# A change to a kernel

A Trainium2 kernel in raw Bass. Each change is traced through the code before it is run; then its result is given, and at the end why.

## The inputs

From the reference program:

~~~python
kernel_name = 'mk_macaron_d1_jaxref_r4_6fc6ba'
~~~

The reference program's inputs, by name, type and shape:

~~~text
L0_attn_x: float32 [16, 512, 256]
L0_attn_q_w1: float32 [256, 256]
L0_attn_q_b1: float32 [256]
L0_attn_q_w2: float32 [256, 256]
L0_attn_q_b2: float32 [256]
L0_attn_k_w1: float32 [256, 256]
L0_attn_k_b1: float32 [256]
L0_attn_k_w2: float32 [256, 256]
L0_attn_k_b2: float32 [256]
L0_attn_v_w: float32 [256, 256]
L0_attn_v_b: float32 [256]
L0_attn_g_w: float32 [256, 256]
L0_attn_g_b: float32 [256]
L0_attn_p_w: float32 [256, 256]
L0_attn_p_b: float32 [256]
L0_ffn_router_weight: float32 [16, 256]
L0_ffn_e_bias: float32 [16]
L0_ffn_gate_w: float32 [16, 128, 256]
L0_ffn_up_w: float32 [16, 128, 256]
L0_ffn_down_w: float32 [16, 256, 128]
L0_ffn_sh_gate_w: float32 [256, 256]
L0_ffn_sh_up_w: float32 [256, 256]
L0_ffn_sh_down_w: float32 [256, 256]
~~~

## The kernel

This version passes the check below. Parts that the changes do not touch are left out, as marked.

~~~python
from collections import Counter
from contextlib import ExitStack
import concourse.bass as bass
from concourse import mybir
ALU = mybir.AluOpType
ACT = mybir.ActivationFunctionType
F32 = mybir.dt.float32
F16 = mybir.dt.float16
I32 = mybir.dt.int32
U32 = mybir.dt.uint32
AX_X = mybir.AxisListType.X
P = 128
SEQS, TOK, D = 16, 512, 256
TT = TOK // P
KT = D // P
HEADS, HD = 16, 16
ATT_SCALE = HD ** -0.5
E, TOPK, GROUPS, TOPG = 16, 4, 4, 2
EG = E // GROUPS
SHARED = 2
NE = E + SHARED
ROUTE_SCALE = 2.5
HALF = 0.5
LN_EPS = 1e-5
J16 = 16
Q32 = TOK // J16
W_SCALE = 64.0
INV_W = 1.0 / W_SCALE
SENTINEL = -1.0e38
MARK = 1.0e38
PADS = 8 - TOPK
SMALL = 16 * 5
ROWS = 16 * 4
K1, Q1, V, G = range(4)
K2, Q2 = range(2)
SLOT = 256
ROW = 2 * D
CHUNKS = (5, 6, 5)
NC = len(CHUNKS)
RING_X = 3
RING_W = 8
RING_S = 3
RING_F = 1
LATE, FILL = 1.5, 1.2
RING_P = 3
RING_Y = 8
RING_H = 3
GATES, DOWNS, SIDES = 2, 1, 4
SWITCH = 1.3
ROUTE_STEPS = 27
ROUTED_AT, BASE_AT, IDX_AT = 16, 18, 21
MIX_STEPS = 4
TABLE_STEPS = 12
CONSTS = 29
def stages():
    out, tile = [], 0
    for ffn in range(2):
        first = SEQS * ffn
        for n in CHUNKS:
            tiles = (n * TOK * TOPK + E * (SLOT - 1)) // SLOT
            tiles += tiles % 2
            out.append(dict(routings=range(first, first + n), region=n * TOK + SLOT, tile=tile, tiles=tiles))
            first, tile = first + n, tile + tiles
    return out
class Plan:
    WEIGHT = dict(
        SP=dict(wload=0.5, load=0.5, store=0.5, zero_rows=1.0, tails=6.0, xload=2.6, ystore=0.5),
        PE=dict(turn_w=0.9, small=0.4, turnR=1.2, logits=0.9, rank=0.4, turn_tab=0.5, gate=1.6, up=1.6, down=0.95,
                turnA=1.2, proj=3.0, second=4.0, gproj=1.6, kv=2.5, z=0.6, apply=2.2, regroup=1.2, out=6.0),
        ACT=dict(small_hi=0.6, w_hi=0.6, w_copy=0.6, norm=2.1, normA=2.1, xs_hi=1.05, xtf_hi=1.03, xtf_lo=1.03, sigmoid=0.9,
                 silu=0.62, yev=0.62, xta_hi=1.2, gelu=2.0, absolute=1.05, exp=2.1, ln=2.1, gate_gelu=1.9, ot=1.6),
        POOL=dict(rootR=1.7, rootA=1.7, scatter=5.1, gather=5.1),
        DVE=dict(small_lo=0.6, w_lo=0.69, group_p=0.5, stats=1.85, xs_lo=1.25, scores=0.8, groups=1.85, experts=2.3,
                 slots=1.5, weights=2.2, table_cols=3.7, table=0.3, prod=0.7, shared_sum=0.7, combine=3.3,
                 statsA=1.85, xta_lo=1.4, add_bias=1.4, gate_bias=0.7, finish=1.25,
                 kv_mask=0.45, mix=3.0, gate_out=1.45, residual=1.4))
    MOVES = dict(wload=0.8, load=1.6, store=1.6, zero_rows=14.0, tails=6.0, xload=2.9, ystore=0.85, scatter=1.7, gather=1.7)
    TABLE = dict(sigmoid=("exp", "gelu", "silu"), silu=("silu",), gelu=("gelu",), gate_gelu=("gelu",), exp=("exp",), ln=("ln",))
    RANK = dict(down=0, silu=0, yev=0, prod=0, rootR=0, rootA=0)
    EARLY = ("stats", "norm", "xs_hi", "xs_lo", "turnR", "xtf_hi", "xtf_lo", "logits", "sigmoid", "scores", "groups",
             "experts", "rank", "slots", "weights")
    TAKES = dict(turnA=2, proj=2, second=2, gproj=1, kv=1, z=1, apply=2, regroup=2, out=2, turnR=2, logits=1,
                 rank=1, turn_w=1, small=1, turn_tab=1)
    GIVES = dict(xta_lo=("turnA", ("xta_lo_done",) * 2, lambda k, b: 2 * k + b + 1),
                 gelu=("proj", ("gelu_done",) * 2, lambda k, b: 2 * k + b + 1),
                 add_bias=("second", ("kq_biased",) * 2, lambda k, b: 2 * k + b + 1),
                 gate_bias=("gproj", ("gate_biased",), lambda k, b: k + 1),
                 kv_mask=("kv", ("kv_masked",), lambda k, b: k + 1),
                 mix=("z", ("mix_step",), lambda k, b: MIX_STEPS * k + 1),
                 gate_out=("apply", ("og_done",) * 2, lambda k, b: TT * k + 2 * b + 2),
                 residual=("out", ("x2_done",) * 2, lambda k, b: 2 * k + b + 1),
                 xtf_lo=("turnR", ("xtf_hi_done", "xtf_lo_done"), lambda k, b: k + 1),
                 sigmoid=("logits", ("scores_done",), lambda k, b: k + 1),
                 slots=("rank", ("route_step",), lambda k, b: ROUTE_STEPS * k + BASE_AT),
                 w_lo=("turn_w", ("w_lo_done",), lambda k, b: k + 1),
                 w_copy=("turn_w", ("w_copied",), lambda k, b: k + 1),
                 small_lo=("small", ("rt_lo_done",), lambda k, b: k + 1),
                 table=("turn_tab", ("tab_done",), lambda k, b: k + 1))
    def __init__(self, split, n_ffn):
        self.engine = {name: e for e, pieces in self.WEIGHT.items() for name in pieces}
        self.weight = {name: w for pieces in self.WEIGHT.values() for name, w in pieces.items()}
        self.free = dict.fromkeys(self.WEIGHT, 0.0)
        self.moved, self.table = 0.0, None
        self.steps, self.count, self.order, self.ended = [], Counter(), {}, {}
        self.begin, self.missing, self.followers, self.open = {}, {}, {}, []
        self.idle = [(b, None, 0, 0.0) for b in range(SIDES)]
        self.banks, self.y_free, self.h_freed_by = {}, {}, {}
        self.rooms = [(i, 0.0) for i in range(RING_X)]
        self.stays, self.stay_count = {}, [0] * RING_X
        self.halves = [(i, None, 0.0) for i in range(2)]
        self.half_of, self.half_count = {}, [0, 0]
        self.units, self.unit_of_pair, self.evicts = [], {}, []
        self.next_pair = self.next_shared = 0
        self.unit_now = {}
        self.stage = stages()
        self.pairs = sum(st["tiles"] for st in self.stage) // 2
        self.split, self.n_weights, self.n_ffn = split, len(split), n_ffn
        self.lay_out()
        self.put_in_order()
    def nth(self, name, key):
        return self.order[name, key]
    def walk(self, pieces):
        for name, key in self.steps:
            if name in pieces:
                pieces[name](key)
    def stage_of(self, r):
        return next(q for q, st in enumerate(self.stage) if r in st["routings"])
    def stage_of_tile(self, t):
        return next(q for q, st in enumerate(self.stage) if st["tile"] <= t < st["tile"] + st["tiles"])
    def piece(self, name, key, *before):
        p = name, key
        self.begin[p], self.missing[p] = 0.0, 0
        for b in before:
            if b in self.ended:
                self.begin[p] = max(self.begin[p], self.ended[b])
            else:
                self.missing[p] += 1
                self.followers.setdefault(b, []).append(p)
        if not self.missing[p]:
            self.open.append(p)
    def happened(self, p, at):
        self.ended[p] = at
        for f in self.followers.pop(p, ()):
            self.begin[f] = max(self.begin[f], at)
            self.missing[f] -= 1
            if not self.missing[f]:
                self.open.append(f)
    def lay_out(self):
        piece = self.piece
        for n in range(self.n_weights):
            pw = n == self.n_weights - 1
            piece("wload", n, *[("next", "wload", n - 1)] * (n > 0), *[("turn_w", n - RING_W)] * (n >= RING_W))
            piece("turn_w", n, ("wload", n), *[("turn_w", n - 1)] * (n > 0), *[("group_p", n)] * pw)
            if self.split[n]:
                piece("w_hi", n, ("turn_w", n))
                piece("w_lo", n, ("w_hi", n))
            else:
                piece("w_copy", n, ("turn_w", n))
        piece("group_p", self.n_weights - 1, ("wload", self.n_weights - 1))
        piece("small", 0, ("turn_w", 2))
        piece("small_hi", 0, ("small", 0))
        piece("small_lo", 0, ("small_hi", 0))
        for i in range(NC):
            piece("zero_rows", i, ("wload", min(12 + 8 * i, self.n_weights - 1)))
        for r in range(2 * SEQS):
            self.route_pieces(r)
        for q in range(2 * NC):
            last = self.stage[q]["routings"][-1]
            piece("table_cols", q, ("weights", last))
            piece("turn_tab", q, ("table_cols", q))
            piece("table", q, ("turn_tab", q))
            for e in range(0, E, 4):
                piece("tails", (q, e), ("table_cols", q), ("zero_rows", 0), *[("next", "tails", (q, e - 4))] * (e > 0))
        for p in range(RING_P):
            self.xload_piece(p)
        for n in range(SEQS):
            self.attention_pieces(n)
            self.sum_pieces("C1", n, n)
            self.sum_pieces("C2", n, SEQS + n)
            piece("store", ("C2", n), ("combine", (SEQS + n, 1)))
        piece("gate", 0)
    def route_pieces(self, r):
        piece, was = self.piece, r > 0
        if r < SEQS:
            piece("load", ("R1", r), *[("next", "load", ("R1", r - 1))] * was)
        piece("stats", r, ("load", ("R1", r)) if r < SEQS else ("residual", r - SEQS), *[("norm", r - 1)] * was)
        piece("rootR", r, ("stats", r))
        piece("norm", r, ("rootR", r), *[("xs_lo", r - 1)] * was)
        piece("xs_hi", r, ("norm", r), *[("scatter", (r - RING_S, TT - 1)), ("turnR", r - RING_S)] * (r >= RING_S))
        piece("xs_lo", r, ("xs_hi", r))
        piece("turnR", r, ("xs_lo", r), *[("turnR", r - 1)] * was,
              *[("shared_up", r - RING_F), ("logits", r - RING_F)] * (r >= RING_F))
        piece("xtf_hi", r, ("turnR", r))
        piece("xtf_lo", r, ("turnR", r))
        piece("logits", r, ("xtf_hi", r), ("xtf_lo", r), ("small_lo", 0))
        piece("sigmoid", r, ("logits", r), *[("weights", r - 1)] * was)
        piece("scores", r, ("sigmoid", r))
        piece("groups", r, ("scores", r))
        piece("experts", r, ("groups", r))
        piece("rank", r, ("experts", r))
        q = self.stage_of(r)
        new = q > 0 and r == self.stage[q]["routings"][0]
        piece("slots", r, ("rank", r), *[("table_cols", q - 1)] * new)
        piece("weights", r, ("slots", r))
        for t in range(TT):
            piece("scatter", (r, t), ("slots", r), *[("next", "scatter", (r, t - 1) if t else (r - 1, TT - 1))] * (was or t > 0))
        piece("store", ("R", r), ("shared_sum", (r, 1)))
    def sum_pieces(self, kind, n, c):
        st = self.stage[self.stage_of(c)]
        self.piece("load", (kind, n), ("ystore", st["tile"] + st["tiles"] - 1), ("store", ("R", c)),
                   *[("next", "load", (kind, n - 1))] * (n > 0))
        for t in range(TT):
            self.piece("gather", (c, t), ("load", (kind, n)), *[("next", "gather", (c, t - 1))] * (t > 0))
        for b in range(2):
            self.piece("combine", (c, b), ("gather", (c, 2 * b + 1)), *[("combine", (c, 0))] * b)
    def attention_pieces(self, n):
        piece, was = self.piece, n > 0
        piece("statsA", n, ("combine", (n, 1)), *[("normA", n - 1)] * was)
        piece("rootA", n, ("statsA", n))
        piece("normA", n, ("rootA", n), *[("apply", n - 1)] * was)
        piece("turnA", n, ("normA", n), *[("gproj", (n - 1, 1))] * was)
        piece("xta_hi", n, ("turnA", n))
        piece("xta_lo", n, ("xta_hi", n))
        for i in range(3):
            piece("proj", (n, i), *([("proj", (n, i - 1))] if i else [("xta_lo", n), ("w_copy", self.n_weights - 1)]),
                  *[("second", (n - 1, i))] * (was and i < 2))
            piece("gelu", (n, i), ("proj", (n, i)))
        for i in range(2):
            piece("second", (n, i), ("gelu", (n, i)), *[("kv", n - 1)] * was, *[("second", (n, 0))] * i)
            piece("add_bias", (n, i), ("second", (n, i)))
            piece("absolute", (n, i), ("add_bias", (n, i)), *[("out" if i else "regroup", n - 1)] * was, *[("absolute", (n, 0))] * i)
            piece("finish", (n, i), ("ln", n), *[("finish", (n, 0))] * i)
            piece("gproj", (n, i), ("xta_lo", n), *[("gate_out", n - 1)] * was, *[("gproj", (n, 0))] * i)
            piece("gate_bias", (n, i), ("gproj", (n, i)))
        piece("exp", n, ("absolute", (n, 0)), ("absolute", (n, 1)))
        piece("ln", n, ("exp", n))
        piece("gate_gelu", n, ("gate_bias", (n, 0)), ("gate_bias", (n, 1)))
        piece("kv", n, ("finish", (n, 1)))
        piece("kv_mask", n, ("kv", n))
        piece("z", n, ("kv_mask", n))
        piece("mix", n, ("z", n))
        piece("apply", n, ("mix", n), ("gelu", (n, 2)), ("gate_gelu", n), ("finish", (n, 1)))
        piece("gate_out", n, ("apply", n))
        piece("regroup", n, ("gate_out", n))
        for b in range(2):
            piece("ot", (n, b), ("regroup", n), *[("ot", (n, 0))] * b)
        piece("out", n, ("ot", (n, 1)))
        piece("residual", n, ("out", n))
    def xload_piece(self, p):
        q = self.stage_of_tile(2 * p)
        last = self.stage[q]["routings"][-1]
        self.piece("xload", p, ("table", q), ("tails", (q, E - 4)), ("scatter", (last, TT - 1)), ("zero_rows", q % NC),
                   *[("next", "xload", p - 1)] * (p > 0))
    def unit_pieces(self, g, unit):
        piece, kind, i = self.piece, *unit[:2]
        freed = self.h_freed_by.get(g - RING_H)
        piece("silu", g, ("gate", g), *[freed] * (g >= RING_H))
        piece("up", g, ("gate", g), *[("prod", g - 1)] * (g > 0))
        piece("prod", g, ("up", g), ("silu", g))
        piece("gate", g + 1, ("up", g), *[("silu", g + 1 - GATES)] * (g + 1 >= GATES))
        if unit[0] == "shared" and unit[2] == 0:
            self.h_freed_by[g] = "down", (g + 1, 1)
            return
        self.h_freed_by[g] = "down", (g, 1)
        for b in range(2):
            before = self.evicts[-DOWNS:][:1] if len(self.evicts) >= DOWNS else []
            self.y_free[g, b] = before[0] if before else None
            piece("down", (g, b), ("prod", g), *before, *[("down", (g, 0))] * b)
            if kind == "pair":
                t = 2 * i + b
                piece("yev", t, ("down", (g, b)), *[("ystore", t - RING_Y)] * (t >= RING_Y), *[("next", "yev", t - 1)] * (t > 0))
                piece("ystore", t, ("yev", t), *[("next", "ystore", t - 1)] * (t > 0))
                self.evicts.append(("yev", t))
            else:
                piece("shared_sum", (i, b), ("down", (g, b)))
                self.evicts.append(("shared_sum", (i, b)))
    def unit_for(self, at):
        if self.units and self.units[-1][0] == "shared" and self.units[-1][2] == 0:
            return at, ("shared", self.units[-1][1], 1)
        best = None
        r, p = self.next_shared, self.next_pair
        if r < 2 * SEQS and ("xtf_lo", r) in self.ended and ("xtf_hi", r) in self.ended and ("w_copy", 2) in self.ended:
            best = max(at, self.ended["xtf_lo", r], self.ended["xtf_hi", r], self.ended["w_copy", 2]), ("shared", r, 0)
        if p < self.pairs and ("xload", p) in self.ended and ("w_copy", self.n_ffn - 1) in self.ended:
            start = max(at, self.ended["xload", p], self.ended["w_copy", self.n_ffn - 1])
            if best is None or start < best[0]:
                best = start, ("pair", p)
        return best
    def rank(self, p):
        name, key = p
        if name == "gate" or name == "up":
            unit = self.unit_now[key] if name == "gate" else self.units[key]
            return LATE if unit[0] == "shared" else FILL
        if name in self.EARLY and key < SEQS:
            return LATE
        return self.RANK.get(name, 1)
    def could_begin(self, p):
        name, key = p
        at = max(self.free[self.engine[name]], self.begin[p])
        if name in self.TABLE and self.table not in self.TABLE[name]:
            at += SWITCH
        if name in self.TAKES:
            n = self.TAKES[name]
            if len(self.idle) < n:
                return None
            return max([at] + [i[3] for i in self.idle[:n]])
        if name == "load":
            spare = 1 if key[0] == "R1" or ("load", ("R1", SEQS - 1)) in self.ended else 2
            return max(at, self.rooms[0][1]) if len(self.rooms) >= spare else None
        if name == "gather" and key[1] % 2 == 0:
            return max(at, self.halves[0][2]) if self.halves else None
        if name == "gate":
            best = self.unit_for(at)
            if best is None:
                return None
            at, self.unit_now[key] = best
        return at
    def put_in_order(self):
        while self.open:
            best = None
            for p in self.open:
                at = self.could_begin(p)
                if at is not None and (best is None or (at, self.rank(p)) < best[:2]):
                    best = at, self.rank(p), p
            if best is None:
                assert self.open == [("gate", len(self.units))], self.open
                break
            at, _, p = best
            self.open.remove(p)
            self.put(p, at)
        self.span = max(self.free.values())
        assert not any(self.missing.values()) and len(self.units) == self.pairs + 4 * SEQS
    def put(self, p, at):
        name, key = p
        k = self.order[p] = self.count[name]
# ... lines 336 to 338 left out
        if name == "down" and self.units[key[0]][0] == "shared":
            weight *= 2
        if name in self.TABLE and self.table not in self.TABLE[name]:
            self.table = self.TABLE[name][0]
# ... lines 343 to 350 left out
        if name == "ot":
            self.idle.append((self.banks["regroup", key[0]][key[1]][0], "ot_done", k + 1, landed))
# ... lines 353 to 370 left out
        if name == "gate":
# ... lines 372 to 380 left out
        self.happened(("next", *p), end)
        if name == "up":
# ... lines 383 to 387 left out
def macaron(nc, x, q_w1, q_b1, q_w2, q_b2, k_w1, k_b1, k_w2, k_b2, v_w, v_b, g_w, g_b, p_w, p_b,
            router_w, e_bias, gate_w, up_w, down_w, sh_gate_w, sh_up_w, sh_down_w, out):
    ctx = ExitStack()
    with ctx:
# ... lines 392 to 426 left out
        before = sb("before", [P, GROUPS, GROUPS])
        after = sb("after", [P, GROUPS, GROUPS])
# ... lines 429 to 455 left out
        second = sb("second", [P, TT * GROUPS])
# ... lines 457 to 483 left out
        tab = sb("tab", [P, NC, 2, tiles_max], I32)
# ... lines 485 to 490 left out
        gate = sb("gate", [P, TT, D])
        kqx = sb("kqx", [P, 2, TT, D])
        soft = sb("soft", [P, 2, TT * D])
        kv = sb("kv", [P, 2, P])
# ... lines 495 to 511 left out
        xd = [nc.dram_tensor(f"xd{i}", [n, ROW], F16) for i, n in enumerate(rows_of[:NC])]
        yd = [nc.dram_tensor(f"yd{i}", [n, D], U32) for i, n in enumerate(rows_of[:NC])]
# ... lines 514 to 558 left out
        spare_zeroed = [sem(f"spare_zeroed{i}") for i in range(NC)]
        tails_filled = sem("tails_filled")
# ... lines 561 to 653 left out
        def combined(engine, c):
            engine.wait_ge(comb_done, 8 * (nth("combine", (c, 1)) + 1))
        def slot_uses(t, ring):
            return [(t - i) // ring + 1 if t >= i else 0 for i in range(ring)]
        def unit_tiles(g):
            kind, i = plan.units[g][:2]
            return (2 * i, 2 * i + 1)
        def tab_of(p, column):
            q = plan.stage_of_tile(2 * p)
            i = 2 * p - stage[q]["tile"]
            return tab[0:1, q % NC, column, i:i + 2]
        def shared_over(r):
            return plan.units.index(("shared", r, 1)) + 1
        unit_of_pair = plan.unit_of_pair
        def quarters(n, b):
            for half in range(2):
                for j1 in range(2):
                    head = 8 * half + 4 * b
                    yield (side("regroup", n, b)[64 * half:64 * half + 64, :]
                           .rearrange("p (h j2 j1 q) -> p h j2 j1 q", h=4, j2=2, j1=2)[:, :, :, j1, :],
                           ot[64 * j1:64 * j1 + 64, :, head:head + 4, :].rearrange("p j2 h q -> p h j2 q"))
        last_route = [st["routings"][-1] for st in stage]
        @block.sync
        def _(sp):
            for i, b in enumerate((g_b, k_b2, q_b2)):
                sp.dma_start(row_bias[:, i, :], b.partition_broadcast(P)).then_inc(rows_loaded, 16)
            sp.dma_start(pb_row, p_b.rearrange("(o d) -> o d", o=1)).then_inc(rows_loaded, 16)
            def wload(n):
                if n >= RING_W:
                    sp.wait_ge(w_turned, n - RING_W + 1)
                kind, i = groups[n]
                for (a, b), src in weight_dmas(kind, i):
                    dst = staging[n % RING_W][:, a:b]
                    if len(src.shape) == 3:
                        dst = dst.rearrange("p (h i) -> p h i", h=src.shape[1])
                    if len(src.shape) == 4:
                        dst = dst.rearrange("p (e h i) -> p e h i", e=2, h=2)
                    sp.dma_start(dst, src).then_inc(w_loaded[n % RING_W], 16)
            def load(key):
                slot, before = stay = plan.stays[key]
                kind, n = key
                if before:
                    sp.wait_ge(xb_stored[slot], 16 * before)
                if kind == "R1":
                    src = xview[n]
                else:
                    r = n if kind == "C1" else SEQS + n
                    stay_stored(sp, stay_of(r))
                    src = rview[r]
                sp.dma_start(rows(stay), src).then_inc(xb_loaded[slot], 16)
            def store(key):
                kind, n = key
                if kind == "R":
                    stay, dst = stay_of(n), rview[n]
                    sp.wait_ge(shared_done, nth("shared_sum", (n, 1)) + 1)
                else:
                    stay, dst = plan.stays[key], oview[n]
                    combined(sp, SEQS + n)
                sp.dma_start(dst, rows(stay)).then_inc(xb_stored[stay[0]], 16)
            def zero_rows(i):
                block_of_zeros = yg[:, 0, 0].rearrange("p k d -> p (k d)").bitcast(F16)[:, 0:2 * ROW]
                if i == 0:
                    sp.wait_ge(consts_ready, CONSTS)
                    sp.dma_start(zeros[:, :].rearrange("(p j) c -> p (j c)", j=2), block_of_zeros).then_inc(zeros_stored, 16)
                spare = xd[i][E * stage[i]["region"]:rows_of[i], :]
                sp.dma_start(spare.rearrange("(p b j) c -> p b (j c)", b=E, j=2),
                             block_of_zeros.unsqueeze(1).broadcast_to([P, E, 2 * ROW])).then_inc(spare_zeroed[i], 16)
            def tails(key):
                q, e = key
                if e == 0:
                    sp.wait_ge(ends_done, q + 1)
                    if q == 0:
                        sp.wait_ge(zeros_stored, 16)
                _, rows4 = nc.values_load_multi_w_load_instructions(
                    ends[0:1, q, e:e + 4], engines=[mybir.EngineType.SP], min_val=0, max_val=E * stage[q]["region"] - SLOT,
                    skip_runtime_bounds_check_because="an expert's rows end within its region, a tile before the next one's")
                for row in rows4:
                    sp.dma_start(xd[q % NC][bass.ds(row, SLOT), :], zeros[:, :]).then_inc(tails_filled, 16)
            row_of = {}
            def xload(p):
                q = plan.stage_of_tile(2 * p)
                if 2 * p == stage[q]["tile"]:
                    sp.wait_ge(tab_done, q + 1)
                    sp.wait_ge(tails_filled, 16 * E * (q + 1))
                    sp.wait_ge(spare_zeroed[q % NC], 16)
                    for i, uses in enumerate(slot_uses(last_route[q], RING_S)):
                        sp.wait_ge(scattered[i], 256 * uses)
                if p >= RING_P:
                    sp.wait_ge(up_done, unit_of_pair[p - RING_P] + 1)
                _, found = nc.values_load_multi_w_load_instructions(
                    tab_of(p, 1), engines=[mybir.EngineType.SP], min_val=0, max_val=rows_of[q] - SLOT,
                    skip_runtime_bounds_check_because="the table holds first rows of whole tiles")
                for a in range(2):
                    row_of[2 * p + a] = found[a]
                    sp.dma_start(xtp[:, p % RING_P, :, a * SLOT:(a + 1) * SLOT], xd[q % NC][bass.ds(found[a], SLOT), :],
                                 transpose=True).then_inc(xp_loaded[p % RING_P], 16)
            def ystore(t):
                q = plan.stage_of_tile(t)
                sp.wait_ge(yev_done, t + 1)
                sp.dma_start(yd[q % NC][bass.ds(row_of.pop(t), SLOT), :].rearrange("(j p) c -> p j c", j=2),
                             ybuf[:, t % RING_Y].bitcast(U32)).then_inc(y_stored[t % RING_Y], 16)
            plan.walk(dict(wload=wload, load=load, store=store, zero_rows=zero_rows, tails=tails, xload=xload, ystore=ystore))
            for slot in range(RING_X):
                sp.wait_ge(xb_stored[slot], 16 * plan.stay_count[slot])
        @block.tensor
        def _(pe):
            def three(out_ap, pairs, more=False):
                n = len(pairs)
                for i, (a_hi, a_lo, b_hi, b_lo) in enumerate(pairs):
                    pe.matmul(out_ap, a_hi, b_hi, start=(i == 0), stop=False)
                    pe.matmul(out_ap, a_hi, b_lo, start=False, stop=False)
                    last = pe.matmul(out_ap, a_lo, b_hi, start=False, stop=(i == n - 1 and not more))
                return last
            def turn_w(n):
                if groups[n][0] == "pw":
                    pe.wait_ge(p_grouped, 2)
                else:
                    pe.wait_ge(w_loaded[n % RING_W], loads_of[n])
                side_is_free(pe, "turn_w", n)
                for b, src in enumerate(blocks_of(n)):
                    last = pe.transpose(side("turn_w", n)[:, b * P:(b + 1) * P], src, ident[:])
                last.then_inc(w_turned, 1)
            def small(_):
                pe.wait_ge(small_loaded, SMALL)
                side_is_free(pe, "small", 0)
                ps = side("small", 0)
                for k in range(KT):
                    pe.transpose(ps[:, k * E:(k + 1) * E], rstage[:, k * P:(k + 1) * P], ident[0:E, 0:E])
                pe.transpose(ps[:, KT * E:KT * E + 3 * KT], bstage, ident[0:3 * KT, 0:3 * KT]).then_inc(small_turned, 1)
            def turnR(r):
                pe.wait_ge(xs_hi_done, r + 1)
                pe.wait_ge(xs_lo_done, r + 1)
                for hl in range(2):
                    side_is_free(pe, "turnR", r, hl)
                    ps16 = side("turnR", r, hl)[:].bitcast(F16)
                    for k in range(KT):
                        for t in range(TT):
                            last = pe.transpose(ps16[:, k * TOK + t * P:k * TOK + (t + 1) * P],
                                                xs[:, r % RING_S, t, hl, k * P:(k + 1) * P], ident16[:])
                    last.then_inc(turnedR, 1)
            def logits(r):
                pe.wait_ge(xtf_hi_done, r + 1)
                pe.wait_ge(xtf_lo_done, r + 1)
                if r == 0:
                    pe.wait_ge(rt_lo_done, 1)
                side_is_free(pe, "logits", r)
                for t in range(TT):
                    c = slice(t * P, (t + 1) * P)
                    last = three(side("logits", r)[:, t * E:(t + 1) * E],
                                 [(xtf[:, r % RING_F, 0, k, c], xtf[:, r % RING_F, 1, k, c], rt_hi[:, k, :], rt_lo[:, k, :]) for k in range(KT)])
                last.then_inc(logits_done, 1)
            def rank(r):
                pe.wait_ge(route_step, ROUTE_STEPS * r + ROUTED_AT)
                side_is_free(pe, "rank", r)
                ps = side("rank", r)
                pe.matmul(ps[:, 0:(TT + 1) * E], earlier16[:], mask[:].rearrange("p t e -> p (t e)"), start=True, stop=False)
                for s in range(1, TT + 1):
                    last = pe.matmul(ps[:, s * E:(TT + 1) * E], ones16[:],
                                     mask[:, 0:TT + 1 - s].rearrange("p t e -> p (t e)"), start=False, stop=(s == TT))
                last.then_inc(rank_done, 1)
            def turn_tab(q):
                pe.wait_ge(table_step, TABLE_STEPS * (q + 1))
                side_is_free(pe, "turn_tab", q)
                ps = side("turn_tab", q)
                for c in range(2):
                    last = pe.transpose(ps[0:1, c * P:(c + 1) * P], t_cols[:, c:c + 1], ident[:])
                last.then_inc(tab_turned, 1)
            expert_of = {}
            def find_experts(p):
# ... lines 823 to 825 left out
                _, expert_of[p] = nc.values_load_multi_w_load_instructions(
                    tab_of(p, 0), engines=[mybir.EngineType.PE], min_val=0, max_val=E - 1,
                    skip_runtime_bounds_check_because="the table's experts are bounded to the last one")
# ... lines 829 to 834 left out
            def gate_or_up(g, m, ps):
                kind, i = plan.units[g][:2]
                if kind == "shared":
# ... lines 838 to 843 left out
                    for k in range(KT):
                        last = pe.matmul(ps[:], gu_lo[:, e, m, k], xtf[:, i % RING_F, 0, k], start=False, stop=(k == KT - 1))
                    return last
                for a in range(2):
# ... lines 848 to 852 left out
                    last = three(ps[:, c], [(w_of(gu_hi, e, m, k), w_of(gu_lo, e, m, k), xp[:, k], xp[:, KT + k])
                                            for k in range(KT)])
                return last
# ... lines 856 to 871 left out
            def up(g):
# ... lines 873 to 875 left out
            def down(key):
# ... lines 877 to 886 left out
                for j in range(2):
                    dst = down_ps[nth("down", key) % DOWNS][:, j * D:(j + 1) * D]
                    if kind == "pair":
# ... lines 890 to 892 left out
                        last = pe.matmul(dst, h[:, g % RING_H, c], w, start=True, stop=True)
                    else:
                        c = slice((2 * b + j) * P, (2 * b + j + 1) * P)
                        for s in range(SHARED):
                            last = pe.matmul(dst, h[:, (g - 1 + s) % RING_H, c], dn[:, E + s, :],
                                             start=(s == 0), stop=(s == SHARED - 1))
                last.then_inc(down_done, 1)
            def turnA(n):
# ... lines 901 to 903 left out
                for k in range(KT):
                    side_is_free(pe, "turnA", n, k)
                    for t in range(TT):
                        last = pe.transpose(side("turnA", n, k)[:, t * P:(t + 1) * P], xna[:, t, k * P:(k + 1) * P], ident[:])
                    last.then_inc(turnedA, 1)
            def proj(key):
# ... lines 910 to 915 left out
                for h in range(2):
                    side_is_free(pe, "proj", key, h)
                    o = slice(h * P, (h + 1) * P)
                    a = (K1, Q1, V)[i]
                    three(side("proj", key, h)[:], [(at_hi[:, a, k, o], at_lo[:, a, k, o], xta[:, 0, k], xta[:, 1, k])
                                                    for k in range(KT)]).then_inc(proj_done, 1)
            def second_(key):
# ... lines 923 to 926 left out
                for t in range(TT):
                    if t % 2 == 0:
                        side_is_free(pe, "second", key, t // 2)
                    dst = side("second", key, t // 2)[:, (t % 2) * D:(t % 2 + 1) * D]
                    for k in range(KT):
                        last = pe.matmul(dst, act32[:, i, k, t * P:(t + 1) * P], at2[:, (K2, Q2)[i], k],
                                         start=(k == 0), stop=(k == KT - 1))
                    if t % 2:
                        last.then_inc(kq2_done, 1)
            def gproj(key):
                n, b = key
                side_is_free(pe, "gproj", key)
                for t in (2 * b, 2 * b + 1):
                    c = slice(t * P, (t + 1) * P)
                    last = three(side("gproj", key)[:, (t % 2) * D:(t % 2 + 1) * D],
                                 [(xta[:, 0, k, c], xta[:, 1, k, c], at_hi[:, G, k], at_lo[:, G, k]) for k in range(KT)])
                last.then_inc(gproj_done, 1)
            def kv_(n):
                pe.wait_ge(kq_summed, 2 * n + 2)
                side_is_free(pe, "kv", n)
                for h in range(2):
                    c = slice(h * P, (h + 1) * P)
                    for t in range(TT):
                        last = pe.matmul(side("kv", n)[:, c], kqx[:, 0, t, c], kqx[:, 1, t, c], start=(t == 0), stop=(t == TT - 1))
                last.then_inc(kv_done, 1)
            def z(n):
                pe.wait_ge(kv_masked, n + 1)
                side_is_free(pe, "z", n)
                pe.matmul(side("z", n)[:, 0:D], ones[:], flat(kv[:]), start=True, stop=True).then_inc(z_done, 1)
            def apply(n):
                pe.wait_ge(mix_step, MIX_STEPS * (n + 1))
                pe.wait_ge(gelu_done, 6 * n + 6)
                for t in range(TT):
                    if t % 2 == 0:
                        side_is_free(pe, "apply", n, t // 2)
                    for h in range(2):
                        at = (t % 2) * D + h * P
                        last = pe.matmul(side("apply", n, t // 2)[:, at:at + P], act32[:, 2, h, t * P:(t + 1) * P], kvi[:, h],
                                         start=True, stop=True)
                    if t % 2:
                        last.then_inc(apply_done, 1)
            def regroup(n):
                pe.wait_ge(og_done, TT * n + TT)
                for hh in range(8):
                    if hh % 4 == 0:
                        side_is_free(pe, "regroup", n, hh // 4)
                    last = pe.transpose(side("regroup", n, hh // 4)[:, (hh % 4) * P:(hh % 4 + 1) * P],
                                        og[:, hh].rearrange("p h j n -> p (h j n)"), ident[:])
                    if hh % 4 == 3:
                        last.then_inc(regrouped, 1)
            def out_(n):
# ... lines 978 to 981 left out
                for t in range(TT):
# ... lines 983 to 989 left out
                    last = pe.matmul(dst, row0_16[:], pb_lo[:], start=False, stop=True)
                    if t % 2:
                        last.then_inc(project_done, 1)
            pe.wait_ge(consts_ready, CONSTS)
            plan.walk(dict(turn_w=turn_w, small=small, turnR=turnR, logits=logits, rank=rank, turn_tab=turn_tab,
                           gate=gate_, up=up, down=down, turnA=turnA, proj=proj, second=second_, gproj=gproj,
                           kv=kv_, z=z, apply=apply, regroup=regroup, out=out_))
        @block.scalar
        def _(act):
# ... lines 999 to 1002 left out
            def small_hi(_):
                ps = side("small", 0)
# ... lines 1005 to 1011 left out
            def w_hi(n):
                act.wait_ge(w_turned, n + 1)
                act.activation(resident(n)[0], side("turn_w", n)[:], ACT.Copy, scale=W_SCALE).then_inc(w_hi_done, 1)
            def w_copy(n):
                act.wait_ge(w_turned, n + 1)
                act.activation(resident(n)[0], side("turn_w", n)[:], ACT.Copy, scale=W_SCALE).then_inc(w_copied, 1)
# ... lines 1018 to 1037 left out
            def xtf_hi(r):
# ... lines 1039 to 1042 left out
                act.activation(flat(xtf[:, r % RING_F, 0]), side("turnR", r, 0)[:].bitcast(F16), ACT.Copy).then_inc(xtf_hi_done, 1)
            def xtf_lo(r):
# ... lines 1045 to 1048 left out
                act.activation(flat(xtf[:, r % RING_F, 1]), side("turnR", r, 1)[:].bitcast(F16), ACT.Copy).then_inc(xtf_lo_done, 1)
            def sigmoid(r):
# ... lines 1051 to 1053 left out
                act.activation(flat(scores[:]), side("logits", r)[:, 0:TT * E], ACT.Tanh,
# ... lines 1055 to 1060 left out
            def yev(t):
                k = nth("down", (unit_of_pair[t // 2], t % 2))
# ... lines 1063 to 1066 left out
            def xta_hi(n):
                for k in range(KT):
# ... lines 1069 to 1071 left out
                    act.activation(xta[:, 0, k].rearrange("p (j q) -> p j q", j=J16),
                                   side("turnA", n, k)[:].rearrange("p (q j) -> p j q", j=J16), ACT.Copy).then_inc(xta_hi_done, 1)
            def gelu(key):
                n, i = key
                for h in range(2):
# ... lines 1077 to 1081 left out
                    act.activation(act32[:, i, h], side("proj", key, h)[:], ACT.Gelu, scale=INV_W,
# ... lines 1083 to 1097 left out
            def gate_gelu(n):
                for b in range(2):
                    act.wait_ge(gate_biased, 2 * n + b + 1)
                    act.activation(gate[:, 2 * b:2 * b + 2], gate[:, 2 * b:2 * b + 2], ACT.Gelu).then_inc(gate_ready, 1)
# ... lines 1102 to 1108 left out
            plan.walk(dict(small_hi=small_hi, w_hi=w_hi, w_copy=w_copy, norm=norm, normA=normA, xs_hi=xs_hi, xtf_hi=xtf_hi,
# ... lines 1110 to 1112 left out
        def _(pool):
# ... lines 1114 to 1171 left out
            def scatter(key):
# ... lines 1173 to 1178 left out
                for k in range(TOPK):
                    pool.indirect_dma_start(
                        out=xd[q % NC][:, :], out_offset=bass.IndirectOffsetOnAxis(ap=idx[:, r % SEQS, t, k:k + 1], axis=0),
                        in_=xs[:, r % RING_S, t].rearrange("p h d -> p (h d)"), in_offset=None).then_inc(scattered[r % RING_S], 16)
            def gather(key):
# ... lines 1184 to 1191 left out
                for j in range(TOPK):
                    pool.indirect_dma_start(
                        out=yg[:, half, t % 2, j].bitcast(U32), out_offset=None, in_=yd[q % NC][:, :],
                        in_offset=bass.IndirectOffsetOnAxis(ap=idx[:, c % SEQS, t, j:j + 1], axis=0)
                        ).then_inc(gathered[2 * half + t % 2], 16)
            plan.walk(dict(rootR=rootR, rootA=rootA, scatter=scatter, gather=gather))
        @block.vector
        def _(dve):
            dve.wait_ge(consts_ready, CONSTS)
            def small_lo(_):
                dve.wait_ge(rt_hi_done, 1)
                dve.wait_ge(bias_turned, 1)
                dve.scalar_tensor_tensor(out=flat(rt_lo[:]), in0=side("small", 0)[:, 0:KT * E], scalar=W_SCALE, in1=flat(rt_hi[:]),
# ... lines 1205 to 1209 left out
            def w_lo(n):
                dve.wait_ge(w_hi_done, nth("w_hi", n) + 1)
                hi, lo = resident(n)
                dve.scalar_tensor_tensor(out=lo, in0=side("turn_w", n)[:], scalar=W_SCALE, in1=hi,
# ... lines 1214 to 1246 left out
            def xta_lo(n):
                for k in range(KT):
                    dve.wait_ge(xta_hi_done, 2 * n + k + 1)
                    src = side("turnA", n, k)[:].rearrange("p (q j) -> p j q", j=J16)
# ... lines 1251 to 1264 left out
            def groups_(r):
# ... lines 1266 to 1268 left out
                route_link(r, 5, dve.tensor_tensor(second[:], second_a[:], second_b[:], ALU.max))
                route_link(r, 6, dve.tensor_tensor(flat(gscore[:]), first[:], second[:], ALU.add))
# ... lines 1271 to 1295 left out
            def slots_(r):
# ... lines 1297 to 1301 left out
                ps = side("rank", r)
# ... lines 1303 to 1322 left out
            def table_cols(q):
# ... lines 1324 to 1346 left out
            def table(q):
                dve.wait_ge(tab_turned, q + 1)
                dve.tensor_copy(tab[0:1, q % NC], side("turn_tab", q)[0:1, 0:2 * P].rearrange("p (c i) -> p c i", c=2)[:, :, 0:tiles_max]
# ... lines 1350 to 1355 left out
            def shared_sum(key):
                r, b = key
                g = shared_over(r) - 1
                k = nth("down", (g, b))
# ... lines 1360 to 1382 left out
            def add_bias(key):
# ... lines 1384 to 1388 left out
                for b in range(2):
                    dve.wait_ge(kq2_done, 4 * n + 2 * i + b + 1)
                    unscale(side("second", key, b), kqx[:, i, 2 * b:2 * b + 2], 1 + i, kq_biased)
            def gate_bias(key):
# ... lines 1393 to 1396 left out
                unscale(side("gproj", key), gate[:, 2 * b:2 * b + 2], 0, gate_biased)
# ... lines 1398 to 1403 left out
            def kv_mask(n):
                dve.wait_ge(kv_done, n + 1)
                dve.tensor_tensor(kv[:], side("kv", n)[:, 0:D].rearrange("p (h m) -> p h m", h=2),
                                  blockmask[:].unsqueeze(1).broadcast_to([P, 2, P]), ALU.mult).then_inc(kv_masked, 1)
            def mix(n):
# ... lines 1409 to 1413 left out
                link(2, dve.scalar_tensor_tensor(out=kvi[:], in0=kv[:], scalar=ATT_SCALE,
# ... lines 1415 to 1419 left out
            def gate_out(n):
                dve.wait_ge(gate_ready, 2 * n + 2)
                dve.wait_ge(kq_summed, 2 * n + 2)
                for t in range(TT):
                    dve.wait_ge(apply_done, 2 * n + t // 2 + 1)
                    dve.tensor_tensor(og[:, :, :, t, :].rearrange("p a h n -> p h a n"),
                                      by_head(side("apply", n, t // 2)[:, (t % 2) * D:(t % 2 + 1) * D]), by_head(gate[:, t, :]),
# ... lines 1427 to 1434 left out
            plan.walk(dict(small_lo=small_lo, w_lo=w_lo, group_p=group_p, stats=stats, statsA=statsA, xs_lo=xs_lo, xta_lo=xta_lo,
                           scores=scores_, groups=groups_, experts=experts_, slots=slots_, weights=weights_,
                           table_cols=table_cols, table=table, prod=prod, shared_sum=shared_sum, combine=combine,
# ... lines 1438 to 1457 left out
~~~

## The check

Each version is built for the chip and then run in the instruction-level simulator with its race detector on. The run must end, and the outputs must be finite and agree with the reference within bounds. A version can fail by a data race, a semaphore race, a deadlock, NaN or inf, wrong values, a read of memory that it has not written, or a refusal by the build. The simulator fills memory that was never written with NaN and refuses most reads of bytes that still belong to an earlier tile.

## Change 1, to the kernel above

~~~diff
--- before.py
+++ after.py
@@ -160,8 +160,6 @@
         piece("small", 0, ("turn_w", 2))
         piece("small_hi", 0, ("small", 0))
         piece("small_lo", 0, ("small_hi", 0))
-        for i in range(NC):
-            piece("zero_rows", i, ("wload", min(12 + 8 * i, self.n_weights - 1)))
         for r in range(2 * SEQS):
             self.route_pieces(r)
         for q in range(2 * NC):
@@ -169,8 +167,6 @@
             piece("table_cols", q, ("weights", last))
             piece("turn_tab", q, ("table_cols", q))
             piece("table", q, ("turn_tab", q))
-            for e in range(0, E, 4):
-                piece("tails", (q, e), ("table_cols", q), ("zero_rows", 0), *[("next", "tails", (q, e - 4))] * (e > 0))
         for p in range(RING_P):
             self.xload_piece(p)
         for n in range(SEQS):
@@ -249,7 +245,7 @@
     def xload_piece(self, p):
         q = self.stage_of_tile(2 * p)
         last = self.stage[q]["routings"][-1]
-        self.piece("xload", p, ("table", q), ("tails", (q, E - 4)), ("scatter", (last, TT - 1)), ("zero_rows", q % NC),
+        self.piece("xload", p, ("table", q), ("scatter", (last, TT - 1)),
                    *[("next", "xload", p - 1)] * (p > 0))
     def unit_pieces(self, g, unit):
         piece, kind, i = self.piece, *unit[:2]
@@ -734,8 +730,6 @@
                 q = plan.stage_of_tile(2 * p)
                 if 2 * p == stage[q]["tile"]:
                     sp.wait_ge(tab_done, q + 1)
-                    sp.wait_ge(tails_filled, 16 * E * (q + 1))
-                    sp.wait_ge(spare_zeroed[q % NC], 16)
                     for i, uses in enumerate(slot_uses(last_route[q], RING_S)):
                         sp.wait_ge(scattered[i], 256 * uses)
                 if p >= RING_P:
~~~

### Trace

1. The hunks, in order.
 - `lay_out` loses the `zero_rows` pieces (three, one per `xd`).
 - `lay_out` loses the `tails` pieces: four per stage, each with four DMAs of `SLOT` rows into `xd[q % NC]`.
 - `xload_piece` loses its edges on `tails` and `zero_rows`.
 - `xload` loses the waits on `tails_filled` and `spare_zeroed[q % NC]`.
 - The functions `zero_rows` and `tails` stay in the `plan.walk` dictionary. Buffers touched include `xd[0..2]` and `zeros`; `xload` reads `xd` into the ring `xtp`.

2. Does the plan still close? `walk` looks only at names in `self.steps`, so a dictionary entry with no step is never called. The only printed pieces that depended on `tails` or `zero_rows` were `xload` and `tails` itself, and both edges went. `missing` therefore reaches zero for `xload` through `table`, `scatter` and the previous `xload`. No planning deadlock follows.

3. Do the removed increments leave a wait behind? `zeros_stored` is waited on only inside `tails`. `tails_filled` and `spare_zeroed` were waited on in `xload`, and both waits went. `ends_done` loses its printed waiter in `tails`, and an increment without a wait stops nobody. No printed wait is left unmet.

4. Did the removed waits order anything else? `tails` waited on `ends_done` and wrote `xd`; `xload` still waits `tab_done, q + 1`. The scattered rows are covered by `sp.wait_ge(scattered[i], 256 * uses)`: one routing is `TT` × `TOPK` = 16 DMAs of 16, so 256 per use. For stage 0, `last_route` is 4, and `slot_uses(4, 3)` gives 2, 2, 1, so the waits are 512, 512, 256. These cover the five routings exactly. The Trainium skill's DMA page states that the full increment means the data landed, so the scatter-to-load order holds. Reuse of `xd` by stage 3 rests on lines that are left out; the diff does not change them.

5. Which rows of `xd[0]` have a writer now? The printed writers were `zero_rows` (spare rows from `E * region`), `tails` (256 rows from each expert's end) and `scatter`. Only `scatter` remains. Stage 0 has 5 routings, so 5 × 512 × 4 = 10240 rows are scattered. The region per expert is 5 × 512 + 256 = 2816 rows, and 16 regions hold 45056 rows before the spare. At least 34816 of those region rows have no writer.

6. Does `xload` read any of them? The tile count is (10240 + 16 × 255) // 256 = 14320 // 256 = 55, rounded up to 56 by `tiles += tiles % 2`. `self.pairs` counts all of them and the ring issues 28 loads for stage 0, each reading two tiles of `SLOT` rows: `xd[q % NC][bass.ds(found[a], SLOT), :]`. That is 56 × 256 = 14336 rows against 10240 scattered rows. If the tiles are distinct, at least 4096 rows are without a writer.

7. Could the table avoid them, for instance by repeating full tiles? `table_cols` is left out, but the assertion text says "the table holds first rows of whole tiles". An expert's rows end anywhere in its region, and the removed text placed a tile of zeros at that end. A region holding, for example, 640 rows is read in tiles 0 to 255, 256 to 511 and 512 to 767; rows 640 to 767 have no writer. Only counts that are all multiples of 256 would avoid this in the expert tiles, and then 40 full tiles leave 16 unused slots, whose place was the spare region that `zero_rows` filled. Stages 0 to 2 each use a fresh `xd`, so no earlier stage supplies those bytes.

8. Would such a read be harmless? `xp` is the moving operand in `gate_or_up`, so a bad row stays in its own column of `ps` and `h`. In `down`, `h[:, g % RING_H, c]` is stationary, so it stays in its own row of `yd`. `gather` fetches rows by `idx`, which names the scattered places. The bad rows should not reach `out`. That protects the final numbers but not the run: the check counts the read of unwritten memory itself, and those bytes hold NaN.

9. The later stages 3 to 5 reuse the three `xd` tensors and would meet old rows as well as unwritten ones; stage 0 comes first.

10. Weighing: plan, semaphores and the scatter order close. The fault is that the first stage's partly filled or spare tiles take rows no instruction wrote. The earliest meeting is an `xload` of stage 0, before any matmul sees NaN. A NaN report at a consumer is the second-best name for the same fault; wrong output values are unlikely because the rows stay separate. The forecast is a read of never-written DRAM.

Verdict before the run: it reads memory that it has not written, or goes out of bounds (chance of passing: 7 in 100).

### Result

The version produced NaN or inf.

~~~text
NonfiniteError: xd0 has 116224 nan elements, 88.671875%
~~~

## Why change 1 failed

Another version passed the same check. Against the failing version:

~~~diff
--- before.py
+++ after.py
@@ -65,8 +65,8 @@
 class Plan:
     WEIGHT = dict(
         SP=dict(wload=0.5, load=0.5, store=0.5, zero_rows=1.0, tails=6.0, xload=2.6, ystore=0.5),
-        PE=dict(turn_w=0.9, small=0.4, turnR=1.2, logits=0.9, rank=0.4, turn_tab=0.5, gate=1.6, up=1.6, down=0.95,
-                turnA=1.2, proj=3.0, second=4.0, gproj=1.6, kv=2.5, z=0.6, apply=2.2, regroup=1.2, out=6.0),
+        PE=dict(turn_w=0.5, small=0.4, turnR=0.95, logits=0.75, rank=0.25, turn_tab=0.3, gate=1.36, up=1.36, down=0.89,
+                turnA=0.95, proj=2.65, second=3.5, gproj=1.36, kv=1.85, z=0.5, apply=1.85, regroup=0.95, out=4.4),
         ACT=dict(small_hi=0.6, w_hi=0.6, w_copy=0.6, norm=2.1, normA=2.1, xs_hi=1.05, xtf_hi=1.03, xtf_lo=1.03, sigmoid=0.9,
                  silu=0.62, yev=0.62, xta_hi=1.2, gelu=2.0, absolute=1.05, exp=2.1, ln=2.1, gate_gelu=1.9, ot=1.6),
         POOL=dict(rootR=1.7, rootA=1.7, scatter=5.1, gather=5.1),
@@ -160,6 +160,8 @@
         piece("small", 0, ("turn_w", 2))
         piece("small_hi", 0, ("small", 0))
         piece("small_lo", 0, ("small_hi", 0))
+        for i in range(NC):
+            piece("zero_rows", i, ("wload", min(12 + 8 * i, self.n_weights - 1)))
         for r in range(2 * SEQS):
             self.route_pieces(r)
         for q in range(2 * NC):
@@ -167,6 +169,8 @@
             piece("table_cols", q, ("weights", last))
             piece("turn_tab", q, ("table_cols", q))
             piece("table", q, ("turn_tab", q))
+            for e in range(0, E, 4):
+                piece("tails", (q, e), ("table_cols", q), ("zero_rows", 0), *[("next", "tails", (q, e - 4))] * (e > 0))
         for p in range(RING_P):
             self.xload_piece(p)
         for n in range(SEQS):
@@ -245,7 +249,7 @@
     def xload_piece(self, p):
         q = self.stage_of_tile(2 * p)
         last = self.stage[q]["routings"][-1]
-        self.piece("xload", p, ("table", q), ("scatter", (last, TT - 1)),
+        self.piece("xload", p, ("table", q), ("tails", (q, E - 4)), ("scatter", (last, TT - 1)), ("zero_rows", q % NC),
                    *[("next", "xload", p - 1)] * (p > 0))
     def unit_pieces(self, g, unit):
         piece, kind, i = self.piece, *unit[:2]
@@ -730,6 +734,8 @@
                 q = plan.stage_of_tile(2 * p)
                 if 2 * p == stage[q]["tile"]:
                     sp.wait_ge(tab_done, q + 1)
+                    sp.wait_ge(tails_filled, 16 * E * (q + 1))
+                    sp.wait_ge(spare_zeroed[q % NC], 16)
                     for i, uses in enumerate(slot_uses(last_route[q], RING_S)):
                         sp.wait_ge(scattered[i], 256 * uses)
                 if p >= RING_P:
~~~

The message's numbers give one tile: 116224 / 0.88671875 = 131072 = 256 × 512, which is `SLOT` × `ROW`. 116224 / 512 = 227 rows of NaN, so 29 rows held data. That fits one `xload` source, `xd[q % NC][bass.ds(found[a], SLOT), :]`, over a partly filled expert tile (likely; the message gives no row offset).

The change drops the `zero_rows` and `tails` pieces. `plan.walk` calls only names in `self.steps`, so both functions stay uncalled. `scatter` is then the only printed writer of `xd`, and it covers only routed rows. The waits on scatter and table are met, and the transposing load takes 227 rows that no instruction wrote; the simulator fills such rows with NaN. The rule comes from the section "The check" and from the message.

The repair restores `piece("zero_rows", ...)`, which makes `zeros` and the spare rows. It restores `piece("tails", ...)`, which writes `SLOT` zero rows at each expert's end, and the edges and waits that put `xload` after both. That cures the unwritten read. The passing version also changes the PE entries of `WEIGHT`; these are numbers for the planner and write no row of `xd`.

On a chip the harm is likely nil (not run). Stale rows stay in their own columns of `gate_or_up` and rows of `down`. `gather` also fetches by the `idx` that `scatter` used, so they should not reach `out`; the lines that fill `idx` are left out.

The trace in hindsight. The forecast named the right event, an unwritten read of `xd` by a stage 0 `xload`; the run labels it NaN. Steps 5 to 7 decided it: only `scatter` remains, and 56 × 256 = 14336 rows against 10240 scattered leave 4096. These recount correctly.

Step 10 is off in "A NaN report at a consumer is the second-best name": the message reports NaN, in `xd0` itself.

The result settles step 7's doubt about the table: a partial tile is read, with 29 written rows. It leaves open step 8's claim that bad rows should not reach `out`.

Step 7 leaned on the omitted `table_cols` and an assertion text. Step 4's reuse remark rests on omitted lines, as it says.

To carry over. When a change removes padding or zeroing writes to a DRAM buffer that is loaded in whole tiles, compare rows loaded with rows scattered, and treat each partial tile with rows that no instruction wrote, in this stage or an earlier one, as an unwritten read even if its rows are never gathered.
